# A change to a kernel

A Trainium2 kernel in raw Bass. Each change is traced through the code before it is run; then its result is given, and at the end why.

## The kernel

This version passes the check below. Parts that the changes do not touch are left out, as marked.

~~~python
from contextlib import ExitStack
import concourse.bass as bass
from concourse import mybir
from concourse.alu_op_type import AluOpType as ALU
ACT = mybir.ActivationFunctionType
F32 = mybir.dt.float32
AX_X = mybir.AxisListType.X
AX_XY = mybir.AxisListType.XY
P = 128
TOK = 49
ROW = 64
ROWS = ROW + TOK
IMAGES = 16
LANES = 2
STEPS = IMAGES // 2 // LANES
LARGE_STEPS = STEPS // 2
D = 192
DC = 96
PATCH = 768
KC = PATCH // P
HEADS = 12
PAIRS = HEADS // 2
DH = 64
DV = D // HEADS
DV1 = DV + 1
REL = 2 * TOK - 1
RAW = HEADS * REL
SHIFTED = RAW - (TOK - 1)
HID = 4 * D
HC = HID // P
CHUNK = 2
GROUPS = HC // CHUNK
EPS = 1e-5
EPS_ATTN = 1e-9
SCALE = DH ** -0.5
SCALE_FFN = DV ** -0.5
KEEP = (D, D // 2, D // 3)
ONES = DC
ATTN_LN = 3
FRONT_LN, BACK_LN = 3, 3
ROW_NAMES = ("tok_b", "ln2_g", "ln2_b", "bo", "gamma", "beta", "b_proj", "b_fc2")
COL6_NAMES = ("ln1_g", "ln1_b", "b_fc1")
COL2_NAMES = ("n1l_g", "n1l_b", "n1s_g", "n1s_b", "n2l_g", "n2l_b", "n2s_g", "n2s_b")
def vit_tower(nc, x, x_t, w_tok, w_q, w_qt, w_k, w_v, r_kernel, pos_t, w_o, w_qkv, w_proj, w_fc1, w_fc2,
              rows, cols6, cols2, gumbel, ident_in, out):
    with ExitStack() as ctx:
        def sb(name, shape):
            return ctx.enter_context(nc.sbuf_tensor(name, shape, F32))
        def sem(name):
            return ctx.enter_context(nc.semaphore(name))
        def lane_sb(name, shape):
            return [sb(f"{name}{w}", shape) for w in range(LANES)]
        def shared_sb(name, shape):
            whole = sb(name, [*shape[:-1], LANES * shape[-1]])
            tail = (slice(None),) * (len(shape) - 1)
            return whole, [whole[tail + (slice(w * shape[-1], (w + 1) * shape[-1]),)] for w in range(LANES)]
        def lane_sem(name):
            return [sem(f"{name}{w}") for w in range(LANES)]
        wtok = sb("wtok", [P, KC, D])
        wtok_mean = sb("wtok_mean", [P, D])
        wtok_c = sb("wtok_c", [P, KC, D])
        gain_768th = sb("gain_768th", [P, KC])
        wq = sb("wq", [DC + 1, 2, 384])
        wk = sb("wk", [DC + 1, 2, 384])
        wv = sb("wv", [DC + 1, 2, DC])
        wqt = sb("wqt", [P, PAIRS, DC + 1])
        rk = sb("rk", [DC, 2, PATCH])
        post = sb("post", [DC, 2, REL])
        rel = sb("rel", [P, PAIRS, REL])
        wrel = sb("wrel", [DC + 1, 2, PAIRS * REL])
        wo = sb("wo", [DC, 2, D])
        wqkv = sb("wqkv", [DC, 2, 3 * D])
        wproj = [sb("wproj_large", [DC, 2, D]), sb("wproj_small", [DC, 2, D])]
        w1 = sb("w1", [DC, 2, HID])
        w2 = sb("w2", [P, HC, D])
        w2_kept = [sb(f"w2_kept{v}", [P, HC, KEEP[v]]) for v in range(3)]
# ... lines 77 to 84 left out
        ident = sb("ident", [P, P + 2])
# ... lines 86 to 89 left out
        def c2(name):
            return col2[:, COL2_NAMES.index(name), :]
        def vec(name):
            return row[:, ROW_NAMES.index(name), :]
        def c6(name):
            return col6[:, COL6_NAMES.index(name), :]
        xt = lane_sb("xt", [P, PATCH])
        xT_first = lane_sb("xT_first", [P, KC, P])
        xT = lane_sb("xT", [P, KC, P])
        emb_mm = lane_sb("emb_mm", [P, D])
        emb = lane_sb("emb", [P, D])
        h = lane_sb("h", [P, D])
        qn = lane_sb("qn", [P, D])
        qn_bo = lane_sb("qn_bo", [P, D])
        h_beta = lane_sb("h_beta", [P, D])
        qnT_all, qnT = shared_sb("qnT", [DC + 1, 2, P])
        qw_all, qw = shared_sb("qw", [P, PAIRS, P])
        k1_all, k1 = shared_sb("k1", [P, PAIRS, P])
        v1 = lane_sb("v1", [P, 2, PAIRS, 2 * DV1])
        raw = lane_sb("raw", [P, RAW])
        posS = lane_sb("posS", [P, RAW])
        sc = lane_sb("sc", [P, HEADS * TOK])
        top = lane_sb("top", [P, HEADS])
        inv = lane_sb("inv", [P, HEADS])
# ... lines 114 to 138 left out
        scratch = [nc.dram_tensor(f"raw_scores{w}", [P, RAW], F32).ap() for w in range(LANES)]
        ps = [ctx.enter_context(nc.psum_tensor(f"ps{w}", [P, 4, 512], F32)) for w in range(LANES)]
# ... lines 141 to 152 left out
        rel_mm = sem("rel_mm")
        rel_ready = sem("rel_ready")
        setup_v = sem("setup_v")
        setup_p = sem("setup_p")
        dve_chain = sem("dve_chain")
# ... lines 158 to 160 left out
        xT_loaded = lane_sem("xT_loaded")
        tok_mm = lane_sem("tok_mm")
        emb_ready = lane_sem("emb_ready")
        h_ready = lane_sem("h_ready")
        qn_ready = lane_sem("qn_ready")
        qnT_mm = lane_sem("qnT_mm")
        qnT_ready = lane_sem("qnT_ready")
        q_mm = sem("q_mm")
        qw_ready = sem("qw_ready")
        k_mm = sem("k_mm")
        k_ready = sem("k_ready")
        pos_mm = lane_sem("pos_mm")
        raw_ready = lane_sem("raw_ready")
        raw_stored = lane_sem("raw_stored")
        pos_loaded = lane_sem("pos_loaded")
        score_mm = [lane_sem("score_mm_a"), lane_sem("score_mm_b")]
        sc_ready = [lane_sem("sc_ready_a"), lane_sem("sc_ready_b")]
# ... lines 178 to 188 left out
        front_var = lane_sem("front_var")
# ... lines 190 to 192 left out
        qn_bo_ready = lane_sem("qn_bo_ready")
# ... lines 194 to 210 left out
        gelu_ready = sem("gelu_ready")
        fc2_mm = lane_sem("fc2_mm")
        rest_ready = lane_sem("rest_ready")
        res_ready = lane_sem("res_ready")
        res_free = lane_sem("res_free")
        BOTH = LANES * 2 * TOK
        QK_BANKS = ((1, 2, 0), (0, 1, 2))
        MLP_BANKS = ((0, 1), (0, 2), (1, 1))
        FRONT = 3
        TOK_LOADED = 16 * 2
        WARM = ((0, 0, 4, 6, 4, 8, 2), (5, 6, 8, 6, 4, 8, 3), (5, 8, 18, 6, 4, 10, 3))
        EARLY = 16 * 3
        KEYS_LOADED = 16 * 2
        REL_LOADED = 16 * 5
        FFN_LOADED = 16 * 5
        ZEROED_V = 2
        def chunks(small):
            return [(v, c) for v in ((2, 1, 0) if small else (0,)) for c in range(0, HC, CHUNK)]
        def chunk_count(n, j, small):
            large = len(chunks(False))
            if not small:
                return n * large + (j + 1)
            per = len(chunks(True))
            return n * per + (LARGE_STEPS * (large - per) + j + 1)
        def blocks(ap):
            return ap.rearrange("p (x t) -> p x t", t=ROW)[:, :, 0:TOK]
        def valid(ap):
            return ap.rearrange("p (b t) -> p b t", b=2)[:, :, 0:TOK]
        def turned(ap):
            return ap.rearrange("p (c t) -> p c t", t=P)[:, :, 0:ROWS]
        block = ctx.enter_context(nc.Block())
        @block.sync
        def _(sp):
            def load_x(m, w):
                for b in range(2):
                    sp.dma_start(xt[w][b * ROW:b * ROW + TOK, :], x[m, w, b]).then_inc(x_loaded[w], 16)
            def shift(m):
                for w in lanes:
                    sp.wait_ge(raw_ready[w], 4 * m + 4)
                    sp.dma_start(scratch[w][0:ROW + TOK, :], raw[w][0:ROW + TOK, :]).then_inc(raw_stored[w], 16)
                for w in lanes:
                    sp.wait_ge(raw_stored[w], 16 * m + 16)
                    for b in range(2):
                        skewed = bass.AP(scratch[w].tensor, b * ROW * RAW + TOK - 1, [[RAW - 1, TOK], [1, SHIFTED]])
                        sp.dma_start(posS[w][b * ROW:b * ROW + TOK, 0:SHIFTED], skewed).then_inc(pos_loaded[w], 16)
            def refill(m, w):
                sp.wait_ge(h_ready[w], m)
                sp.dma_start(xT[w][:], x_t[m, w]).then_inc(xT_loaded[w], 16)
                load_x(m, w)
            def store(n, w):
                sp.wait_ge(res_ready[w], n + 2)
                for b in range(2):
                    sp.dma_start(out[n, w, b], res[w][b * ROW:b * ROW + TOK, :]).then_inc(res_free[w], 16)
            lanes = range(LANES)
            sp.dma_start(wtok[:], w_tok).then_inc(tok_loaded, 16)
            for w in lanes:
                sp.dma_start(xT_first[w][:], x_t[0, w]).then_inc(first_loaded[w], 16)
            for w in lanes:
                sp.wait_ge(xt_zeroed, w + 1)
                load_x(0, w)
            for dst, src in ((wqt, w_qt), (wq, w_q), (wk, w_k), (wv, w_v), (wo, w_o)):
                sp.dma_start(dst[:], src).then_inc(rel_loaded, 16)
            for w in lanes:
                sp.dma_start(xT[w][:], x_t[1, w]).then_inc(xT_loaded[w], 16)
            for dst, src in ((col2, cols2), (wqkv, w_qkv), (wproj[0], w_proj), (w1, w_fc1), (w2, w_fc2)):
                sp.dma_start(dst[:], src).then_inc(ffn_loaded, 16)
            sp.wait_ge(posS_zeroed, LANES)
            for w in lanes:
                sp.wait_ge(front_var[w], 1)
                load_x(1, w)
            shift(0)
# ... lines 282 to 294 left out
        def _(pool):
            chain = [0]
            def link(ins):
                chain[0] += 1
                ins.then_inc(pool_chain, 1)
                pool.wait_ge(pool_chain, chain[0])
            def restart():
                pool.sem_clear(pool_chain)
                chain[0] = 0
# ... lines 304 to 317 left out
            def rsqrt(m, w, i):
# ... lines 319 to 321 left out
                pool.tensor_tensor(rstd[w][:, i, 0:1], var_eps[w][:, i, 0:1], minus_half[:, 0:1],
                                   ALU.pow).then_inc(done, 1)
            def rsqrt_twice(m, w, i):
                var, done = moment(m, w, i)
                pool.tensor_tensor(var_eps[w][:, i, 0:1], var, pool_eps[:, 0:1], ALU.add)
                link(pool.tensor_scalar(var_eps[w][:, i, 1:2], var, 1.0 + EPS, EPS * EPS, ALU.mult, ALU.add))
                pool.tensor_tensor(rstd[w][:, i, :], var_eps[w][:, i, :], minus_half[:], ALU.pow).then_inc(done, 1)
            def front_a(m):
                for i in (1, 2):
                    for w in lanes:
                        rsqrt(m, w, i)
            def front_b(m):
                for w in lanes:
                    pool.wait_ge(h_ready[w], m + 1)
                    pool.tensor_tensor(h_beta[w][:], h[w][:], vec("beta"), ALU.add).then_inc(h_beta_ready[w], 1)
                    pool.wait_ge(qn_ready[w], m + 1)
                    pool.tensor_tensor(qn_bo[w][:], qn[w][:], vec("bo"), ALU.add).then_inc(qn_bo_ready[w], 1)
            def step(n, small, ahead):
                restart()
                for w in lanes:
                    rsqrt(n, w, 3)
                    rsqrt_twice(n, w, 4)
                for w in lanes:
                    pool.wait_ge(f_ready[w], n + 1)
                    pool.tensor_tensor(f_b[w][:], f[w][:], bproj_small[:] if small else vec("b_proj"),
                                       ALU.add).then_inc(f_b_ready[w], 1)
                if ahead:
                    front_b(n + 1)
                for w in lanes:
                    rsqrt(n, w, 5)
                if not small:
                    for w in lanes:
                        rsqrt(n + 2, w, 0)
                    front_a(n + 2)
                for w in lanes:
                    pool.wait_ge(f2_ready[w], n + 1)
                    link(pool.tensor_tensor(rest[w][:], h1[w][:], f2[w][:], ALU.add))
                    pool.tensor_tensor(rest_b[w][:], rest[w][:], b2_small[:] if small else vec("b_fc2"),
                                       ALU.add).then_inc(rest_ready[w], 1)
            def small_setup():
                restart()
                def times(dst, src, g):
                    link(pool.tensor_scalar(dst, src, g, 1.0, ALU.mult, ALU.mult))
# ... lines 365 to 398 left out
        def _(act):
            lanes = range(LANES)
            def zero_psum(w):
                act.activation(ps[w][:].rearrange("p b c -> p (b c)"), pool_zero[:].to_broadcast([P, 4 * 512]),
                               ACT.Copy).then_inc(zeroed_a, 1)
# ... lines 404 to 408 left out
            for dst, src in ((row, bass.AP(rows.tensor, 0, [[0, P], [D, len(ROW_NAMES)], [1, D]])),
                             (ident, ident_in), (gum, bass.AP(gumbel.tensor, 0, [[0, P], [1, 3]]))):
                act.dma_start(dst[:], src).then_inc(early_loaded, 16)
            zero_psum(1)
            def transposed_probs(n, w, a):
                act.wait_ge(pT_mm[a][w], n + 1)
                act.activation(probT[w][:, 0:3, 0:ROWS], turned(ps[w][:, 0, 0:384]), ACT.Copy).then_inc(pT_ready_act[a][w], 1)
            def exp_scores(n, w, a):
                act.wait_ge(sc_ready[a][w], n + 1)
                if a == 0:
                    dst = prob[w][:, :, :, 0:TOK].rearrange("p m r t -> p r m t")
                    src = sc[w][:].rearrange("p (r m t) -> p r m t", r=2, t=TOK)
                else:
                    dst = prob[w][:, :, :, 0:TOK].rearrange("p m r t -> p (m r) t")
                    src = sc[w][:].rearrange("p (n t) -> p n t", t=TOK)
                act.activation(dst, src, ACT.Exp).then_inc(prob_ready[a][w], 1)
            def transposed_av(n, w, a):
                act.wait_ge(avT_mm[a][w], n + 1)
                act.activation(avT[w][:, :, 0:ROWS], turned(ps[w][0:DC, 1, 0:2 * P]), ACT.Copy).then_inc(avT_ready[a][w], 1)
            def affine_columns(n, w, done, dst, gain, shift, ready, of):
                act.wait_ge(done[w], n + 1)
                for c in of:
                    last = act.activation(dst[w][:, c, 0:ROWS], ps[w][0:DC, 1, c * P:c * P + ROWS], ACT.Identity,
                                          scale=gain[:, c:c + 1], bias=shift[:, c:c + 1])
                last.then_inc(ready[w], 1)
            def front_embed(m, bank=FRONT, of=range(LANES)):
                for w in of:
                    act.wait_ge(tok_mm[w], m + 1)
                    act.activation(emb_mm[w][:], ps[w][:, bank, 0:D], ACT.Copy).then_inc(emb_ready[w], 1)
            def front_queries(m):
                for w in lanes:
                    act.wait_ge(qnT_mm[w], m + 1)
                    act.activation(qnT[w][0:DC, :, 0:ROWS], turned(ps[w][0:DC, FRONT, 0:2 * P]), ACT.Copy).then_inc(qnT_ready[w], 1)
            def raw_scores(m, g):
                for w in lanes:
                    act.wait_ge(pos_mm[w], 4 * m + (g + 1))
                    act.activation(raw[w][:, g * 3 * REL:(g + 1) * 3 * REL], ps[w][:, FRONT, 0:3 * REL],
                                   ACT.Copy).then_inc(raw_ready[w], 1)
            def step(n, small, ahead):
                size = "s" if small else "l"
                for i in range(3):
                    act.wait_ge(k_mm, 3 * n + (i + 1))
                    act.activation(blocks(k1_all[:, 2 * i:2 * i + 2, :].rearrange("p m t -> p (m t)")),
                                   ps[1][:, QK_BANKS[1][i], 0:2 * BOTH].rearrange("p (x t) -> p x t", t=TOK),
                                   ACT.Copy).then_inc(k_ready, 1)
                for w in lanes:
                    exp_scores(n, w, 0)
                    if not small:
                        front_embed(n + 2, of=(w,))
                    transposed_probs(n, w, 0)
                for w in lanes:
                    transposed_av(n, w, 0)
                if ahead:
                    front_queries(n + 1)
                    raw_scores(n + 1, 0)
                    raw_scores(n + 1, 1)
                    raw_scores(n + 1, 2)
                for w in lanes:
                    affine_columns(n, w, nT_mm, nT, c2(f"n1{size}_g"), c2(f"n1{size}_b"), nT_ready, (0, 1))
                for w in lanes:
                    exp_scores(n, w, 1)
                    transposed_probs(n, w, 1)
                for w in lanes:
                    transposed_av(n, w, 1)
                act.activation(table_in[:], pool_zero[:], ACT.Gelu)
                if ahead:
                    raw_scores(n + 1, 3)
                for w in lanes:
                    affine_columns(n, w, n2T_mm, n2T, c2(f"n2{size}_g"), c2(f"n2{size}_b"), n2T_ready, (0,))
                for j, (v, c) in enumerate(chunks(small)):
                    act.wait_ge(fc1_mm, chunk_count(n, j, small))
                    w, bank = MLP_BANKS[j % GROUPS]
                    for i in range(CHUNK):
                        last = act.activation(
                            blocks(hid_all[:, j, i, :]),
                            ps[w][:, bank, i * BOTH:(i + 1) * BOTH].rearrange("p (x t) -> p x t", t=TOK),
                            ACT.Gelu, bias=c6("b_fc1")[:, c + i:c + i + 1])
                    last.then_inc(gelu_ready, 1)
            act.wait_ge(rel_mm, 1)
            for r in range(2):
                last = act.activation(rel[:, 3 * r:3 * r + 3, :], ps[1][:, r, 0:3 * REL], ACT.Copy)
            last.then_inc(rel_ready, 1)
            front_embed(0)
            act.wait_ge(rel_mm, 2)
            for r in range(2):
                for c in range(2):
                    last = act.activation(wrel[:, c, :].rearrange("p (m r t) -> p m r t", r=2, t=REL)[:, :, r, :],
                                          ps[r][0:DC + 1, c, 0:3 * REL].rearrange("p (m t) -> p m t", t=REL),
                                          ACT.Copy, scale=SCALE)
            last.then_inc(rel_ready, 1)
            front_queries(0)
            front_embed(1, bank=2)
            for g in range(4):
                raw_scores(0, g)
            act.wait_ge(ffn_loaded, FFN_LOADED)
            act.wait_ge(zeroed_p, 1)
            with act.Fori(0, LARGE_STEPS) as n:
                step(n, False, True)
# ... lines 507 to 509 left out
        def _(dve):
            lanes = range(LANES)
            chain = [0]
            def link(ins):
                chain[0] += 1
                ins.then_inc(dve_chain, 1)
                dve.wait_ge(dve_chain, chain[0])
            def restart():
                dve.sem_clear(dve_chain)
                chain[0] = 0
# ... lines 520 to 525 left out
            dve.wait_ge(tok_loaded, TOK_LOADED)
            dve.tensor_scalar(gain_768th[:], c6("ln1_g"), 1.0 / PATCH, None, ALU.mult).then_inc(setup_v, 1)
            for w in lanes:
                dve.memset(res[w][:, 0:DC], 0.0).then_inc(res_free[w], 32)
                dve.memset(res[w][:, DC:D], 0.0).then_inc(res_ready[w], 1)
                dve.memset(posS[w][:], 0.0).then_inc(posS_zeroed, 1)
                dve.memset(qnT[w][ONES:ONES + 1, :, :], 1.0)
                dve.memset(inv[w][:], 1.0)
            def fold():
                dve.wait_ge(setup_mm, 1)
                link(dve.tensor_copy(wtok_mean[:], ps[0][:, 0, 0:D]))
                for c in range(KC):
                    last = dve.scalar_tensor_tensor(out=wtok_c[:, c, :], in0=wtok[:, c, :], scalar=c6("ln1_g")[:, c:c + 1],
                                                    in1=wtok_mean[:], op0=ALU.mult, op1=ALU.subtract)
                last.then_inc(setup_v, 1)
                dve.wait_ge(setup_mm, 2)
                dve.wait_ge(early_loaded, EARLY)
                dve.tensor_tensor(tok_bias[:], ps[0][:, 1, 0:D], vec("tok_b"), ALU.add).then_inc(bias_read, 1)
                dve.wait_ge(bias_read, 1)
            def moments(w, i, src):
# ... lines 546 to 552 left out
            def mean(w, i):
                return mv[w][:, i, 0:1]
            def inv_dev(w, i, twice=0):
                return rstd[w][:, i, twice:twice + 1]
            def rstd_done(m, w, i):
                if i < FRONT_LN:
                    dve.wait_ge(front_rstd[w], m * FRONT_LN + (i + 1))
                else:
                    dve.wait_ge(back_rstd[w], m * BACK_LN + (i - FRONT_LN + 1))
            def normalise(m, w, i, src, dst, twice=0):
                rstd_done(m, w, i)
                return dve.tensor_scalar(dst, src, mean(w, i), inv_dev(w, i, twice), ALU.subtract, ALU.mult)
            def normalise_affine(m, w, i, src, gain, shift, dst):
                centre(m, w, i, src, gain)
                return scale_shift(m, w, i, shift, dst)
# ... lines 568 to 574 left out
            def scale_shift(m, w, i, shift, dst):
                rstd_done(m, w, i)
                return dve.scalar_tensor_tensor(out=dst, in0=yc[w][:], scalar=inv_dev(w, i), in1=shift,
                                                op0=ALU.mult, op1=ALU.add)
            def per_head(ap):
                return ap.unsqueeze(2).to_broadcast([P, HEADS, TOK])
# ... lines 581 to 604 left out
            def values(n, w, a):
                dst = (v1, v2)[a][w]
                dve.wait_ge(v_mm[a][w], n + 1)
                for r in range(2):
                    rows_ = slice(r * ROW, (r + 1) * ROW)
                    o = dst[rows_, :, :, r * DV1:r * DV1 + DV]
                    i = ps[w][rows_, 0, 0:D].rearrange("p (b m d) -> p b m d", b=2, d=DV)
                    last = dve.tensor_copy(o, i)
                last.then_inc(v_ready[a][w], 1)
            def transposed_probs(n, w, a):
                dve.wait_ge(pT_mm[a][w], n + 1)
                dve.tensor_copy(probT[w][:, 3:6, 0:ROWS], turned(ps[w][:, 1, 0:384])).then_inc(
                    pT_ready_dve[a][w], 1)
# ... lines 618 to 633 left out
            def hidden(n, w):
                dve.wait_ge(h_beta_ready[w], n + 1)
                scale_shift(n, w, 3, h_beta[w][:], h1[w][:]).then_inc(h1_ready[w], 1)
                dve.wait_ge(h1_ready[w], n + 1)
                moments(w, 4, h1[w][:])
            def twice_normalised(n, w):
                normalise(n, w, 4, h1[w][:], nr[w][:], twice=1).then_inc(nr_ready[w], 1)
            def once_normalised(n, w):
                normalise(n, w, 4, h1[w][:], f[w][:]).then_inc(f_ready[w], 1)
            def second_chunk(n, w, size):
                dve.wait_ge(n2T_mm[w], n + 1)
                dve.tensor_scalar(n2T[w][:, 1, 0:ROWS], ps[w][0:DC, 0, 0:ROWS], c2(f"n2{size}_g")[:, 1:2],
                                  c2(f"n2{size}_b")[:, 1:2], ALU.mult, ALU.add).then_inc(n2T_ready_dve[w], 1)
            def front_patch(m, w):
                dve.wait_ge(x_loaded[w], 32 * m + 32)
                moments(w, 0, xt[w][:])
            def front_embed(m):
                for w in lanes:
                    dve.wait_ge(emb_ready[w], m + 1)
                    rstd_done(m, w, 0)
                    link(dve.scalar_tensor_tensor(out=emb[w][:], in0=emb_mm[w][:], scalar=inv_dev(w, 0),
                                                  in1=tok_bias[:], op0=ALU.mult, op1=ALU.add))
                    moments(w, 1, emb[w][:])
            def front_h(m, first=False):
                for w in lanes:
                    if not first:
                        dve.wait_ge(h_beta_ready[w], m)
                    normalise_affine(m, w, 1, emb[w][:], vec("ln2_g"), vec("ln2_b"), h[w][:]).then_inc(h_ready[w], 1)
                    dve.wait_ge(h_ready[w], m + 1)
                    moments(w, 2, h[w][:])
            def front_query(m, first=False):
                for w in lanes:
                    if not first:
                        dve.wait_ge(qn_bo_ready[w], m)
                        dve.wait_ge(qnT_mm[w], m)
                    normalise(m, w, 2, h[w][:], qn[w][:]).then_inc(qn_ready[w], 1)
            def step(n, small, ahead):
                size = "s" if small else "l"
                restart()
                for i in range(3):
                    dve.wait_ge(q_mm, 3 * n + (i + 1))
                    dve.tensor_scalar(blocks(qw_all[:, 2 * i:2 * i + 2, :].rearrange("p m t -> p (m t)")),
                                      ps[0][:, QK_BANKS[0][i], 0:2 * BOTH].rearrange("p (x t) -> p x t", t=TOK),
                                      SCALE, None, ALU.mult).then_inc(qw_ready, 1)
                for w in lanes:
                    values(n, w, 0)
                for w in lanes:
                    softmax_front(n, w, 0)
                transposed_probs(n, 0, 0)
                attended(n, 0, 0)
# ... lines 684 to 693 left out
                for w in lanes:
                    dve.wait_ge(q2_mm[w], n + 1)
                    dve.tensor_scalar(q2[w][:].rearrange("p c (b t) -> p c b t", b=2)[:, :, :, 0:TOK],
                                      ps[w][0:DC, 2, 0:4 * TOK].rearrange("p (c b t) -> p c b t", c=2, b=2),
                                      SCALE_FFN, None, ALU.mult).then_inc(q2_ready[w], 1)
                    dve.wait_ge(k2_mm[w], n + 1)
                    for r in range(2):
# ... lines 701 to 751 left out
        def _(pe):
            lanes = range(LANES)
            def chunk_each(src, w):
                for c in range(2):
                    last = pe.transpose(ps[w][0:DC, 1 - c, 0:ROWS], src[w][0:ROWS, c * DC:(c + 1) * DC],
                                        ident[0:ROWS, 0:ROWS])
                return last
            def features(src, w):
                def into(bank):
                    for c in range(2):
                        last = pe.transpose(ps[w][0:DC, bank, c * P:c * P + ROWS], src[w][0:ROWS, c * DC:(c + 1) * DC],
                                            ident[0:ROWS, 0:ROWS])
                    return last
                return into
            def every_other(weights, r):
                return weights.rearrange("p (m r d) -> p m r d", r=2, d=DV)[:, :, r, :]
            def tokens(srcT, w, c):
                return valid(srcT[w][:, c, :])
# ... lines 770 to 788 left out
                def turn():
                    pe.wait_ge(av_ready[a][w], n + 1)
                    features(av, w)(1).then_inc(avT_mm[a][w], 1)
# ... lines 792 to 798 left out
            def stay_warm(count, w, bank):
                for i in range(count):
                    pe.matmul(ps[w][:, bank, 0:P], ident[:, 0:P], ident[:, 0:P], start=True, stop=True)
            def run_back(n, a, weights, between, fill=False, warm=(0, 0)):
                ahead_, behind = (back(n, w, a, weights) for w in lanes)
                def embed(w):
                    if fill:
                        front_embed(xT, xT_loaded, 16 * n + 32, FRONT, (w,))
# ... lines 807 to 829 left out
                behind[3]()
            def front_embed(src, loaded, count, bank, of=range(LANES)):
                for w in of:
                    pe.wait_ge(loaded[w], count)
                    for c in range(KC):
                        last = pe.matmul(ps[w][:, bank, 0:D], src[w][:, c, :], wtok_c[:, c, :],
                                         start=(c == 0), stop=(c == KC - 1))
                    last.then_inc(tok_mm[w], 1)
            def front_queries(m, of=range(LANES)):
                for w in of:
                    pe.wait_ge(qn_ready[w], m + 1)
                    features(qn, w)(FRONT).then_inc(qnT_mm[w], 1)
            def all_read(read, count):
                for w in lanes:
                    pe.wait_ge(read[w], count)
            def front_scores(m, g, of=range(LANES)):
                for w in of:
                    if g == 0:
                        pe.wait_ge(qnT_ready[w], m + 1)
                    else:
                        pe.wait_ge(raw_ready[w], 4 * m + g)
                    pe.matmul(ps[w][0:ROWS, FRONT, 0:3 * REL], qnT[w][:, g // 2, 0:ROWS],
                              wrel[:, g // 2, (g % 2) * 3 * REL:(g % 2 + 1) * 3 * REL],
                              start=True, stop=True).then_inc(pos_mm[w], 1)
            def fc1(n, j, v, c, small):
                if j == 0:
# ... lines 856 to 883 left out
            def step(n, small, ahead):
                def queries_between(w):
                    if ahead:
                        if not small:
                            pe.wait_ge(emb_ready[w], n + 3)
                        front_queries(n + 1, (w,))
                def scores_between(w):
                    if ahead:
                        front_scores(n + 1, 3, (w,))
                for w, weights, done in ((0, wq, q_mm), (1, wk, k_mm)):
                    for m in range(PAIRS):
                        bank = QK_BANKS[w][m // 2]
                        if m % 2 == 0 and bank == 0:
                            pe.wait_ge(res_ready[w], n + 1)
                        last = pe.matmul(ps[w][:, bank, (m % 2) * BOTH:(m % 2 + 1) * BOTH],
                                         weights[:, m // 3, (m % 3) * P:(m % 3 + 1) * P],
                                         blocks(qnT_all[:, m // 3, :]), start=True, stop=True)
                        if m % 2 == 1:
                            last.then_inc(done, 1)
                for w in lanes:
                    if w == 0:
                        pe.wait_ge(qw_ready, 3 * n + 3)
                    else:
                        pe.wait_ge(qw_ready, 3 * n + 3)
                        pe.wait_ge(k_ready, 3 * n + 3)
                    for b in range(2):
                        for r in range(2):
                            for c in range(2):
                                last = pe.matmul(ps[w][r * ROW:r * ROW + TOK, 0, b * DC + c * 48:b * DC + (c + 1) * 48],
                                                 qnT[w][:, c, b * ROW:b * ROW + TOK], every_other(wv[:, c, :], r),
                                                 start=True, stop=True)
                    last.then_inc(v_mm[0][w], 1)
                for w in lanes:
                    for m in range(PAIRS):
                        for b in range(2):
                            cols = slice(b * ROW, b * ROW + TOK)
                            for r in range(2):
                                half = slice(r * DH, (r + 1) * DH)
                                last = pe.matmul(ps[w][b * ROW:b * ROW + TOK, 1 + r, m * TOK:(m + 1) * TOK],
                                                 qw[w][half, m, cols], k1[w][half, m, cols], start=True, stop=True)
                    last.then_inc(score_mm[0][w], 1)
                warm = WARM[0 if not small else 1 if ahead else 2]
                all_read(raw_ready, 4 * n + 4)
                run_back(n, 0, wo, queries_between, fill=not small, warm=warm[0:2])
                if ahead:
                    front_scores(n + 1, 0)
# ... lines 930 to 932 left out
                def turn_norm(w):
                    pe.wait_ge(nr_ready[w], n + 1)
                    features(nr, w)(1).then_inc(nT_mm[w], 1)
                turn_norm(0)
                stay_warm(warm[6], 0, 2)
# ... lines 938 to 993 left out
            for m in range(PAIRS):
                for c in range(2):
                    last = pe.matmul(ps[1][:, m // 3, (m % 3) * REL:(m % 3 + 1) * REL], rk[:, c, m * P:(m + 1) * P],
                                     post[:, c, :], start=(c == 0), stop=(c == 1))
            last.then_inc(rel_mm, 1)
            pe.wait_ge(setup_v, 2)
            front_embed(xT_first, first_loaded, 16, FRONT)
            pe.wait_ge(rel_loaded, REL_LOADED)
            pe.wait_ge(rel_ready, 1)
            pe.wait_ge(bias_read, 1)
            for m in range(PAIRS):
                for r in range(2):
                    half = slice(r * DH, (r + 1) * DH)
                    last = pe.matmul(ps[r][0:DC + 1, m // 3, (m % 3) * REL:(m % 3 + 1) * REL], wqt[half, m, :],
                                     rel[half, m, :], start=True, stop=True)
            last.then_inc(rel_mm, 1)
            front_embed(xT, xT_loaded, 16, 2)
            pe.wait_ge(rel_ready, 2)
            pe.wait_ge(early_loaded, EARLY)
            pe.wait_ge(zeroed_p, 1)
            all_read(emb_ready, 1)
            front_queries(0)
            for g in range(4):
                front_scores(0, g)
            all_read(emb_ready, 2)
            pe.wait_ge(ffn_loaded, FFN_LOADED)
            with pe.Fori(0, LARGE_STEPS) as n:
                step(n, False, True)
            pe.wait_ge(setup_p, 1)
            step(LARGE_STEPS, True, True)
            step(LARGE_STEPS + 1, True, False)
def _chunked(w, rows):
    return w.reshape(-1, rows, w.shape[-1]).transpose(1, 0, 2)
def kernel(**inputs):
# ... lines 1028 to 1030 left out
    g = {k: np.asarray(v) for k, v in inputs.items()}
    side = g["x"].shape[-1] // 16
    patches = g["x"].reshape(IMAGES, 3, side, 16, side, 16).transpose(0, 2, 4, 3, 5, 1)
    patches = patches.reshape(STEPS, LANES, 2, TOK, KC, P)
    patches_t = np.zeros((STEPS, LANES, P, KC, 2, ROW), np.float32)
    patches_t[..., 0:TOK] = patches.transpose(0, 1, 5, 4, 2, 3)
    w_qt = np.zeros((HEADS, DH, DC + 1), np.float32)
    for n in range(HEADS):
        group, at = n // 3, (n // 3 % 2) * 48
        w_qt[n, :, at:at + 48] = g["L0_attn_Wq"][group][:, (n % 3) * DH:(n % 3 + 1) * DH].T
        w_qt[n, :, ONES] = g["L0_attn_r_r_bias"][n]
    def grouped(weights, bias):
        w = np.zeros((DC + 1, 2, 2 * weights.shape[-1]), np.float32)
        for k in range(4):
            r, c = k % 2 * 48, k % 2 * weights.shape[-1]
            w[r:r + 48, k // 2, c:c + weights.shape[-1]] = weights[k]
        w[ONES] = bias.reshape(2, -1)
        return w
    parity = np.zeros((P, 2), np.float32)
    for r in range(2):
        parity.reshape(P // 32, 2, DV, 2)[:, r, :, r] = 1.0
    columns = {"ln1_g": g["L0_tok_ln1_g"], "ln1_b": g["L0_tok_ln1_b"], "b_fc1": g["L0_ffn_b_fc1"]}
    vectors = {"tok_b": "L0_tok_b", "ln2_g": "L0_tok_ln2_g", "ln2_b": "L0_tok_ln2_b",
               "bo": "L0_attn_bo", "gamma": "L0_attn_gamma", "beta": "L0_attn_beta",
               "b_proj": "L0_ffn_b_proj", "b_fc2": "L0_ffn_b_fc2"}
    positions = g["L0_attn_position_embeds"][1:REL + 1].T
    w_qkv = g["L0_ffn_w_qkv"].reshape(D, 3, PAIRS // 2, 2, 2 * DV)
    w_qkv = np.concatenate([w_qkv[:, 0:2].transpose(0, 1, 3, 2, 4).reshape(D, 2 * D), w_qkv[:, 2].reshape(D, D)], axis=1)
    arrays = {
        "x": patches.reshape(STEPS, LANES, 2, TOK, PATCH),
        "x_t": patches_t.reshape(STEPS, LANES, P, KC, P),
        "w_qt": w_qt.reshape(PAIRS, P, DC + 1).transpose(1, 0, 2),
        "w_tok": _chunked(g["L0_tok_W"].T, P),
        "w_q": grouped(g["L0_attn_Wq"], g["L0_attn_r_w_bias"]),
        "w_k": grouped(g["L0_attn_Wk"], g["L0_attn_bk"]),
        "w_v": grouped(g["L0_attn_Wv"], g["L0_attn_bv"]),
        "r_kernel": _chunked(g["L0_attn_r_kernel"].reshape(D, PATCH), DC),
        "pos_t": _chunked(positions, DC),
        "w_o": _chunked(g["L0_attn_Wo"], DC),
        "w_qkv": _chunked(w_qkv, DC),
        "w_proj": _chunked(g["L0_ffn_w_proj"], DC),
        "w_fc1": _chunked(g["L0_ffn_w_fc1"], DC),
        "w_fc2": _chunked(g["L0_ffn_w_fc2"], P),
        "rows": np.stack([g[vectors[k]] for k in ROW_NAMES]),
        "cols6": np.stack([columns[k].reshape(6, P).T for k in COL6_NAMES], axis=1),
# ... lines 1076 to 1081 left out
    for name, a in arrays.items():
        a = np.ascontiguousarray(a)
        feeds[f"{name}_dram"] = a
        args[name] = nc.dram_tensor(f"{name}_dram", a.shape, mybir.dt.from_np(a.dtype), kind="ExternalInput").ap()
    args["out"] = nc.dram_tensor("out_dram", (STEPS, LANES, 2, TOK, D), F32, kind="ExternalOutput").ap()
# ... lines 1087 to 1090 left out
~~~

## The check

Each version is built for the chip and then run in the instruction-level simulator with its race detector on. The run must end, and the outputs must be finite and agree with the reference within bounds. A version can fail by a data race, a semaphore race, a deadlock, NaN or inf, wrong values, a read of memory that it has not written, or a refusal by the build. The simulator fills memory that was never written with NaN and refuses most reads of bytes that still belong to an earlier tile. The race detector takes semaphore waits and drains, with what follows from them, as order. Queue order serves between TensorE's matmuls and transposes, except in the row-tile case below; on another engine it does not order a compute instruction's write after an earlier compute instruction's read, whatever the distance. It also counts as data races, when nothing orders them, two engines on one PSUM bank and 32-partition quadrant, reads included; two matmuls from different row tiles of one tiling mode into one bank and quadrant; and two Pool instructions in which different Q7 cores both read or both write the same 16 partitions, the cores being counted from each operand's start partition. A wait on an engine's compute instruction covers its earlier compute instructions. Most reads of SBUF or PSUM bytes last written under another tensor's name are refused, padding included.

## Change 1, to the kernel above

~~~diff
--- before.py
+++ after.py
@@ -35,13 +35,14 @@
 SCALE = DH ** -0.5
 SCALE_FFN = DV ** -0.5
 KEEP = (D, D // 2, D // 3)
-ONES = DC
+FEAT = D // 4
+WIDE = ROW + FEAT + 1
 ATTN_LN = 3
 FRONT_LN, BACK_LN = 3, 3
 ROW_NAMES = ("tok_b", "ln2_g", "ln2_b", "bo", "gamma", "beta", "b_proj", "b_fc2")
 COL6_NAMES = ("ln1_g", "ln1_b", "b_fc1")
 COL2_NAMES = ("n1l_g", "n1l_b", "n1s_g", "n1s_b", "n2l_g", "n2l_b", "n2s_g", "n2s_b")
-def vit_tower(nc, x, x_t, w_tok, w_q, w_qt, w_k, w_v, r_kernel, pos_t, w_o, w_qkv, w_proj, w_fc1, w_fc2,
+def vit_tower(nc, x, x_t, w_tok, w_qc, w_qt, w_kt, w_v, r_kernel, pos_t, w_o, w_qkv, w_proj, w_fc1, w_fc2,
               rows, cols6, cols2, gumbel, ident_in, out):
     with ExitStack() as ctx:
         def sb(name, shape):
@@ -60,14 +61,15 @@
         wtok_mean = sb("wtok_mean", [P, D])
         wtok_c = sb("wtok_c", [P, KC, D])
         gain_768th = sb("gain_768th", [P, KC])
-        wq = sb("wq", [DC + 1, 2, 384])
-        wk = sb("wk", [DC + 1, 2, 384])
-        wv = sb("wv", [DC + 1, 2, DC])
-        wqt = sb("wqt", [P, PAIRS, DC + 1])
+        wqc = sb("wqc", [P, PAIRS, WIDE])
+        wqt = sb("wqt", [P, PAIRS, WIDE])
+        wkt = sb("wkt", [P, PAIRS, ROW])
+        wqk = sb("wqk", [WIDE, PAIRS, P])
+        wv = sb("wv", [WIDE, 2, DC])
         rk = sb("rk", [DC, 2, PATCH])
         post = sb("post", [DC, 2, REL])
         rel = sb("rel", [P, PAIRS, REL])
-        wrel = sb("wrel", [DC + 1, 2, PAIRS * REL])
+        wrel = sb("wrel", [WIDE, 2, PAIRS * REL])
         wo = sb("wo", [DC, 2, D])
         wqkv = sb("wqkv", [DC, 2, 3 * D])
         wproj = [sb("wproj_large", [DC, 2, D]), sb("wproj_small", [DC, 2, D])]
@@ -99,12 +101,11 @@
         emb_mm = lane_sb("emb_mm", [P, D])
         emb = lane_sb("emb", [P, D])
         h = lane_sb("h", [P, D])
-        qn = lane_sb("qn", [P, D])
+        qn = lane_sb("qn", [P, 4, ROW])
         qn_bo = lane_sb("qn_bo", [P, D])
         h_beta = lane_sb("h_beta", [P, D])
-        qnT_all, qnT = shared_sb("qnT", [DC + 1, 2, P])
+        qnT_all, qnT = shared_sb("qnT", [WIDE, 2, P])
         qw_all, qw = shared_sb("qw", [P, PAIRS, P])
-        k1_all, k1 = shared_sb("k1", [P, PAIRS, P])
         v1 = lane_sb("v1", [P, 2, PAIRS, 2 * DV1])
         raw = lane_sb("raw", [P, RAW])
         posS = lane_sb("posS", [P, RAW])
@@ -167,8 +168,6 @@
         qnT_ready = lane_sem("qnT_ready")
         q_mm = sem("q_mm")
         qw_ready = sem("qw_ready")
-        k_mm = sem("k_mm")
-        k_ready = sem("k_ready")
         pos_mm = lane_sem("pos_mm")
         raw_ready = lane_sem("raw_ready")
         raw_stored = lane_sem("raw_stored")
@@ -214,7 +213,7 @@
         res_ready = lane_sem("res_ready")
         res_free = lane_sem("res_free")
         BOTH = LANES * 2 * TOK
-        QK_BANKS = ((1, 2, 0), (0, 1, 2))
+        Q_BANKS = (1, 2, 0)
         MLP_BANKS = ((0, 1), (0, 2), (1, 1))
         FRONT = 3
         TOK_LOADED = 16 * 2
@@ -268,7 +267,7 @@
             for w in lanes:
                 sp.wait_ge(xt_zeroed, w + 1)
                 load_x(0, w)
-            for dst, src in ((wqt, w_qt), (wq, w_q), (wk, w_k), (wv, w_v), (wo, w_o)):
+            for dst, src in ((wqt, w_qt), (wqc, w_qc), (wkt, w_kt), (wv, w_v), (wo, w_o)):
                 sp.dma_start(dst[:], src).then_inc(rel_loaded, 16)
             for w in lanes:
                 sp.dma_start(xT[w][:], x_t[1, w]).then_inc(xT_loaded[w], 16)
@@ -335,7 +334,8 @@
                     pool.wait_ge(h_ready[w], m + 1)
                     pool.tensor_tensor(h_beta[w][:], h[w][:], vec("beta"), ALU.add).then_inc(h_beta_ready[w], 1)
                     pool.wait_ge(qn_ready[w], m + 1)
-                    pool.tensor_tensor(qn_bo[w][:], qn[w][:], vec("bo"), ALU.add).then_inc(qn_bo_ready[w], 1)
+                    pool.tensor_tensor(qn_bo[w][:].rearrange("p (g d) -> p g d", g=4), qn[w][:, :, 0:FEAT],
+                                       vec("bo").rearrange("p (g d) -> p g d", g=4), ALU.add).then_inc(qn_bo_ready[w], 1)
             def step(n, small, ahead):
                 restart()
                 for w in lanes:
@@ -431,14 +431,14 @@
                     last = act.activation(dst[w][:, c, 0:ROWS], ps[w][0:DC, 1, c * P:c * P + ROWS], ACT.Identity,
                                           scale=gain[:, c:c + 1], bias=shift[:, c:c + 1])
                 last.then_inc(ready[w], 1)
-            def front_embed(m, bank=FRONT, of=range(LANES)):
+            def front_embed(m, of=range(LANES)):
                 for w in of:
                     act.wait_ge(tok_mm[w], m + 1)
-                    act.activation(emb_mm[w][:], ps[w][:, bank, 0:D], ACT.Copy).then_inc(emb_ready[w], 1)
+                    act.activation(emb_mm[w][:], ps[w][:, FRONT, 0:D], ACT.Copy).then_inc(emb_ready[w], 1)
             def front_queries(m):
                 for w in lanes:
                     act.wait_ge(qnT_mm[w], m + 1)
-                    act.activation(qnT[w][0:DC, :, 0:ROWS], turned(ps[w][0:DC, FRONT, 0:2 * P]), ACT.Copy).then_inc(qnT_ready[w], 1)
+                    act.activation(qnT[w][:, :, 0:ROWS], turned(ps[w][0:WIDE, FRONT, 0:2 * P]), ACT.Copy).then_inc(qnT_ready[w], 1)
             def raw_scores(m, g):
                 for w in lanes:
                     act.wait_ge(pos_mm[w], 4 * m + (g + 1))
@@ -446,11 +446,6 @@
                                    ACT.Copy).then_inc(raw_ready[w], 1)
             def step(n, small, ahead):
                 size = "s" if small else "l"
-                for i in range(3):
-                    act.wait_ge(k_mm, 3 * n + (i + 1))
-                    act.activation(blocks(k1_all[:, 2 * i:2 * i + 2, :].rearrange("p m t -> p (m t)")),
-                                   ps[1][:, QK_BANKS[1][i], 0:2 * BOTH].rearrange("p (x t) -> p x t", t=TOK),
-                                   ACT.Copy).then_inc(k_ready, 1)
                 for w in lanes:
                     exp_scores(n, w, 0)
                     if not small:
@@ -493,11 +488,17 @@
             for r in range(2):
                 for c in range(2):
                     last = act.activation(wrel[:, c, :].rearrange("p (m r t) -> p m r t", r=2, t=REL)[:, :, r, :],
-                                          ps[r][0:DC + 1, c, 0:3 * REL].rearrange("p (m t) -> p m t", t=REL),
+                                          ps[r][0:WIDE, c, 0:3 * REL].rearrange("p (m t) -> p m t", t=REL),
                                           ACT.Copy, scale=SCALE)
             last.then_inc(rel_ready, 1)
+            act.wait_ge(rel_mm, 3)
+            for r in range(2):
+                last = act.activation(wqk[:, :, r * ROW:(r + 1) * ROW],
+                                      ps[r][0:WIDE, 2, 0:PAIRS * ROW].rearrange("p (m t) -> p m t", t=ROW),
+                                      ACT.Copy, scale=SCALE)
+            last.then_inc(rel_ready, 1)
+            front_embed(1)
             front_queries(0)
-            front_embed(1, bank=2)
             for g in range(4):
                 raw_scores(0, g)
             act.wait_ge(ffn_loaded, FFN_LOADED)
@@ -529,7 +530,8 @@
                 dve.memset(res[w][:, 0:DC], 0.0).then_inc(res_free[w], 32)
                 dve.memset(res[w][:, DC:D], 0.0).then_inc(res_ready[w], 1)
                 dve.memset(posS[w][:], 0.0).then_inc(posS_zeroed, 1)
-                dve.memset(qnT[w][ONES:ONES + 1, :, :], 1.0)
+                dve.memset(qn[w][:, :, FEAT:FEAT + 1], 1.0)
+                dve.memset(qn[w][:, :, FEAT + 1:ROW], 0.0)
                 dve.memset(inv[w][:], 1.0)
             def fold():
                 dve.wait_ge(setup_mm, 1)
@@ -666,15 +668,16 @@
                     if not first:
                         dve.wait_ge(qn_bo_ready[w], m)
                         dve.wait_ge(qnT_mm[w], m)
-                    normalise(m, w, 2, h[w][:], qn[w][:]).then_inc(qn_ready[w], 1)
+                    normalise(m, w, 2, h[w][:].rearrange("p (g d) -> p g d", g=4),
+                              qn[w][:, :, 0:FEAT]).then_inc(qn_ready[w], 1)
             def step(n, small, ahead):
                 size = "s" if small else "l"
                 restart()
                 for i in range(3):
                     dve.wait_ge(q_mm, 3 * n + (i + 1))
-                    dve.tensor_scalar(blocks(qw_all[:, 2 * i:2 * i + 2, :].rearrange("p m t -> p (m t)")),
-                                      ps[0][:, QK_BANKS[0][i], 0:2 * BOTH].rearrange("p (x t) -> p x t", t=TOK),
-                                      SCALE, None, ALU.mult).then_inc(qw_ready, 1)
+                    dve.tensor_copy(blocks(qw_all[:, 2 * i:2 * i + 2, :].rearrange("p m t -> p (m t)")),
+                                    ps[0][:, Q_BANKS[i], 0:2 * BOTH].rearrange("p (x t) -> p x t",
+                                                                               t=TOK)).then_inc(qw_ready, 1)
                 for w in lanes:
                     values(n, w, 0)
                 for w in lanes:
@@ -838,7 +841,11 @@
             def front_queries(m, of=range(LANES)):
                 for w in of:
                     pe.wait_ge(qn_ready[w], m + 1)
-                    features(qn, w)(FRONT).then_inc(qnT_mm[w], 1)
+                    for c in range(2):
+                        last = pe.transpose(ps[w][0:WIDE, FRONT, c * P:c * P + ROWS],
+                                            qn[w][0:ROWS, :, :].rearrange("p g d -> p (g d)")[:, c * P:c * P + WIDE],
+                                            ident[0:ROWS, 0:ROWS])
+                    last.then_inc(qnT_mm[w], 1)
             def all_read(read, count):
                 for w in lanes:
                     pe.wait_ge(read[w], count)
@@ -890,22 +897,19 @@
                 def scores_between(w):
                     if ahead:
                         front_scores(n + 1, 3, (w,))
-                for w, weights, done in ((0, wq, q_mm), (1, wk, k_mm)):
-                    for m in range(PAIRS):
-                        bank = QK_BANKS[w][m // 2]
-                        if m % 2 == 0 and bank == 0:
-                            pe.wait_ge(res_ready[w], n + 1)
-                        last = pe.matmul(ps[w][:, bank, (m % 2) * BOTH:(m % 2 + 1) * BOTH],
-                                         weights[:, m // 3, (m % 3) * P:(m % 3 + 1) * P],
-                                         blocks(qnT_all[:, m // 3, :]), start=True, stop=True)
-                        if m % 2 == 1:
-                            last.then_inc(done, 1)
-                for w in lanes:
+                for m in range(PAIRS):
+                    bank = Q_BANKS[m // 2]
+                    if m % 2 == 0 and bank == 0:
+                        pe.wait_ge(res_ready[0], n + 1)
+                    last = pe.matmul(ps[0][:, bank, (m % 2) * BOTH:(m % 2 + 1) * BOTH], wqk[:, m, :],
+                                     blocks(qnT_all[:, m // 3, :]), start=True, stop=True)
+                    if m % 2 == 1:
+                        last.then_inc(q_mm, 1)
+                for w in (1, 0):
                     if w == 0:
                         pe.wait_ge(qw_ready, 3 * n + 3)
                     else:
-                        pe.wait_ge(qw_ready, 3 * n + 3)
-                        pe.wait_ge(k_ready, 3 * n + 3)
+                        pe.wait_ge(res_ready[1], n + 1)
                     for b in range(2):
                         for r in range(2):
                             for c in range(2):
@@ -918,9 +922,10 @@
                         for b in range(2):
                             cols = slice(b * ROW, b * ROW + TOK)
                             for r in range(2):
-                                half = slice(r * DH, (r + 1) * DH)
+                                half = slice(r * ROW, r * ROW + FEAT + 1)
                                 last = pe.matmul(ps[w][b * ROW:b * ROW + TOK, 1 + r, m * TOK:(m + 1) * TOK],
-                                                 qw[w][half, m, cols], k1[w][half, m, cols], start=True, stop=True)
+                                                 qw[w][half, m, cols], qnT[w][half, m // 3, cols],
+                                                 start=True, stop=True)
                     last.then_inc(score_mm[0][w], 1)
                 warm = WARM[0 if not small else 1 if ahead else 2]
                 all_read(raw_ready, 4 * n + 4)
@@ -1004,18 +1009,26 @@
             for m in range(PAIRS):
                 for r in range(2):
                     half = slice(r * DH, (r + 1) * DH)
-                    last = pe.matmul(ps[r][0:DC + 1, m // 3, (m % 3) * REL:(m % 3 + 1) * REL], wqt[half, m, :],
+                    last = pe.matmul(ps[r][0:WIDE, m // 3, (m % 3) * REL:(m % 3 + 1) * REL], wqt[half, m, :],
                                      rel[half, m, :], start=True, stop=True)
             last.then_inc(rel_mm, 1)
-            front_embed(xT, xT_loaded, 16, 2)
+            for m in range(PAIRS):
+                for r in range(2):
+                    half = slice(r * DH, (r + 1) * DH)
+                    last = pe.matmul(ps[r][0:WIDE, 2, m * ROW:(m + 1) * ROW], wqc[half, m, :], wkt[half, m, :],
+                                     start=True, stop=True)
+            last.then_inc(rel_mm, 1)
+            all_read(emb_ready, 1)
+            front_embed(xT, xT_loaded, 16, FRONT)
             pe.wait_ge(rel_ready, 2)
             pe.wait_ge(early_loaded, EARLY)
             pe.wait_ge(zeroed_p, 1)
-            all_read(emb_ready, 1)
-            front_queries(0)
+            for w in lanes:
+                pe.wait_ge(emb_ready[w], 2)
+                front_queries(0, (w,))
             for g in range(4):
                 front_scores(0, g)
-            all_read(emb_ready, 2)
+            pe.wait_ge(rel_ready, 3)
             pe.wait_ge(ffn_loaded, FFN_LOADED)
             with pe.Fori(0, LARGE_STEPS) as n:
                 step(n, False, True)
@@ -1034,18 +1047,25 @@
     patches = patches.reshape(STEPS, LANES, 2, TOK, KC, P)
     patches_t = np.zeros((STEPS, LANES, P, KC, 2, ROW), np.float32)
     patches_t[..., 0:TOK] = patches.transpose(0, 1, 5, 4, 2, 3)
-    w_qt = np.zeros((HEADS, DH, DC + 1), np.float32)
-    for n in range(HEADS):
-        group, at = n // 3, (n // 3 % 2) * 48
-        w_qt[n, :, at:at + 48] = g["L0_attn_Wq"][group][:, (n % 3) * DH:(n % 3 + 1) * DH].T
-        w_qt[n, :, ONES] = g["L0_attn_r_r_bias"][n]
-    def grouped(weights, bias):
-        w = np.zeros((DC + 1, 2, 2 * weights.shape[-1]), np.float32)
-        for k in range(4):
-            r, c = k % 2 * 48, k % 2 * weights.shape[-1]
-            w[r:r + 48, k // 2, c:c + weights.shape[-1]] = weights[k]
-        w[ONES] = bias.reshape(2, -1)
+    order = [6 * (m // 3) + 3 * r + m % 3 for m in range(PAIRS) for r in range(2)]
+    def by_head(weights, bias):
+        w = np.zeros((HEADS, DH, ROW), np.float32)
+        for n, head in enumerate(order):
+            w[n, :, 0:FEAT] = weights[head // 3][:, head % 3 * DH:(head % 3 + 1) * DH].T
+            w[n, :, FEAT] = bias[head]
         return w
+    def query_side(bias):
+        w = np.zeros((PAIRS, 2, DH, 2, ROW), np.float32)
+        for n, head in enumerate(by_head(g["L0_attn_Wq"], bias)):
+            w[n // 2, n % 2, :, n % 2] = head
+        return w.reshape(PAIRS, P, 2 * ROW)[:, :, 0:WIDE].transpose(1, 0, 2)
+    w_kt = by_head(g["L0_attn_Wk"], g["L0_attn_bk"].reshape(HEADS, DH))
+    w_v = np.zeros((2, ROW, 2, HEADS // 2, DV), np.float32)
+    for n, head in enumerate(order):
+        cols = slice(head % 3 * DV, (head % 3 + 1) * DV)
+        w_v[n % 2, 0:FEAT, n // 6, n % 6] = g["L0_attn_Wv"][head // 3][:, cols]
+        w_v[n % 2, FEAT, n // 6, n % 6] = g["L0_attn_bv"].reshape(HEADS, DV)[head]
+    w_o = g["L0_attn_Wo"].reshape(HEADS, DV, D)[order].reshape(D, D)
     parity = np.zeros((P, 2), np.float32)
     for r in range(2):
         parity.reshape(P // 32, 2, DV, 2)[:, r, :, r] = 1.0
@@ -1059,14 +1079,14 @@
     arrays = {
         "x": patches.reshape(STEPS, LANES, 2, TOK, PATCH),
         "x_t": patches_t.reshape(STEPS, LANES, P, KC, P),
-        "w_qt": w_qt.reshape(PAIRS, P, DC + 1).transpose(1, 0, 2),
+        "w_qc": query_side(g["L0_attn_r_w_bias"]),
+        "w_qt": query_side(g["L0_attn_r_r_bias"]),
         "w_tok": _chunked(g["L0_tok_W"].T, P),
-        "w_q": grouped(g["L0_attn_Wq"], g["L0_attn_r_w_bias"]),
-        "w_k": grouped(g["L0_attn_Wk"], g["L0_attn_bk"]),
-        "w_v": grouped(g["L0_attn_Wv"], g["L0_attn_bv"]),
-        "r_kernel": _chunked(g["L0_attn_r_kernel"].reshape(D, PATCH), DC),
+        "w_kt": w_kt.reshape(PAIRS, P, ROW).transpose(1, 0, 2),
+        "w_v": w_v.reshape(2 * ROW, 2, DC)[0:WIDE],
+        "r_kernel": _chunked(g["L0_attn_r_kernel"][:, order].reshape(D, PATCH), DC),
         "pos_t": _chunked(positions, DC),
-        "w_o": _chunked(g["L0_attn_Wo"], DC),
+        "w_o": _chunked(w_o, DC),
         "w_qkv": _chunked(w_qkv, DC),
         "w_proj": _chunked(g["L0_ffn_w_proj"], DC),
         "w_fc1": _chunked(g["L0_ffn_w_fc1"], DC),
~~~

### Trace

1. Hunks in order.
 - Constants: `ONES` goes; `FEAT` = 48, `WIDE` = 64+48+1 = 113.
 - Buffers: `wq`/`wk` become `wqc`, `wkt` and a computed `wqk` [113, 6, 128]; `wqt`, `wv`, `wrel`, `qnT` widen to 113; `qn` becomes [P, 4, 64]; `k1` goes.
 - Semaphores: `k_mm`, `k_ready` go. `Q_BANKS` = (1, 2, 0).
 - SP: the five `rel_loaded` DMAs carry the new names.
 - Pool: `qn_bo` reads `qn[w][:, :, 0:FEAT]`.
 - ACT: `front_embed` always reads bank `FRONT`; `front_queries` copies 113 partitions; the key copies go; a wait for `rel_mm` 3 and two `wqk` copies are added; `front_embed(1)` moves ahead of `front_queries(0)`.
 - DVE: memsets of the `qn` pads; `normalise` into the padded view; a copy instead of a scale for `qw`.
 - PE: wide transposes; query matmuls with `wqk`; lane 1 values first; scores against `qnT`; twelve new setup matmuls in bank 2; the second embed moves to `FRONT`.
 - Host: head order, `w_qc`, `w_qt`, `w_kt`, `w_v`, `w_o`, `r_kernel` are rearranged.

2. Does the host layout agree with the device? `order` for n = 2m+r is 6*(m//3)+3r+m%3. For m=0, r=1 it is head 3, group 1; for m=4, r=0 it is head 7, group 2; for m=5, r=1 it is head 11, group 3. The group is 2*(m//3)+r, which lies in `qnT` chunk m//3 at partitions 64r to 64r+47. `w_v[n % 2, ..., n // 6, n % 6]` puts the head at chunk m//3, column position 2*(m%3)+r, as `every_other` reads it. `r_kernel` and `w_o` carry the same permutation. The layout agrees, given that `r_kernel` has heads on axis 1 and the query biases have heads on axis 0, which the former indexing and reshapes suggest.

3. Does `qn` feed the transposes fully? Flat columns 0:113 and 128:241 hold features, a one at 48 or 112 within the chunk, and zeros at 49:64. The pads come from DVE memsets before the `normalise` that increments `qn_ready`; PE waits for `qn_ready`, covering those earlier writes. ACT then fills all 113 partitions of `qnT`, columns 0:113. `blocks` reads 0:49 and 64:113 of each lane. Every read byte has a writer.

4. Is the folded score right? `wqk[f, m, 64r+e]` = SCALE times the sum over d of `wqc[d, m, f]*wkt[d, m, e]`. The query matmul gives `qw` on 128 partitions. Scores contract e = 0..48 of `qw` with `qnT` at partitions 64r to 64r+48; e = 48 meets the one and supplies the key bias. SCALE is applied once, so the DVE copy is consistent. Both operands start at partition 0 or 64; r selects bank 1 or 2, so two row tiles do not share a bank.

5. Setup PSUM. The twelve new matmuls write `ps[r][0:WIDE, 2, ...]`, 6*64 = 384 fp32, within one bank; r=0 and r=1 go to different tensors. PE has passed `rel_loaded` 80 (five DMAs) and `rel_ready` 1. ACT waits for `rel_mm` 3 to read bank 2; PE waits for `rel_ready` 3 before the loop. The last `rel_ready` value, formerly 2, is now 3 and matches its three increments.

6. Bank `FRONT` in setup. PE: `all_read(emb_ready, 1)`, second embed into `FRONT`, then `pe.wait_ge(emb_ready[w], 2)` and the transposes. ACT: `front_embed(0)`, the `wrel` and `wqk` copies, `front_embed(1)`, `front_queries(0)`. ACT's read of each embed precedes the next PE write. No cycle appears: `front_embed(1)` needs `tok_mm` 2, which needs only `emb_ready` 1 and earlier values. The bank is ordered.

7. Does moving ACT's `front_embed(1)` forward harm its destination? It writes `emb_mm[w][:]`, the same single buffer that `front_embed(0)` wrote. The reader of image pair 0 is DVE: `dve.wait_ge(emb_ready[w], m + 1)`, `rstd_done(m, w, 0)`, then `scalar_tensor_tensor(... in0=emb_mm[w][:] ... in1=tok_bias[:] ...)`. For m=0 that read must finish before ACT writes for m=1.
 Formerly ACT ran `front_queries(0)` first. That waits for `qnT_mm` 1, which PE raises after `qn_ready` 1, which DVE raises after the embed read, the h and the query normalisation. This ordered the read before the write in both lanes.
 Now the write stands before that wait. Its own wait is `act.wait_ge(tok_mm[w], 2)`.

8. Can `tok_mm` 2 imply DVE's read by another route? Its PE predecessors in the printed lines are `setup_v` 2, `first_loaded`, `rel_loaded`, `rel_ready` 1, `bias_read` 1, `emb_ready` 1 and `xT_loaded[w]` 16. `setup_v` 2 and `bias_read` 1 come from DVE's `fold`; `bias_read` is on the instruction that writes `tok_bias`. The embed reads `tok_bias`, so it must follow that instruction and neither count covers it. `xT_loaded` 16 is the initial DMA of `x_t[1, w]`, issued before any `h_ready` wait. `emb_ready` 1 is ACT's own copy, the event that merely permits the DVE read. ACT's waits on `rel_mm` 2 and 3 reach back to the same PE events.
 DVE's setup call order is partly left out, but no increment among those predecessors can follow the embed read. The read also waits for Pool's rstd, which can delay it further. Hence the DVE read of `emb_mm[w]` for m=0 and the ACT write for m=1 are unordered in both lanes. The Trainium skill's architecture page describes engines as independent streams synchronised only through semaphores, so nothing else supplies the order.

9. Remaining places. In `step`, lane 1 values wait for `res_ready[1]`, lane 0 for `qw_ready` 3n+3, before any score reads `qw`; n=0 gives 3, n=1 gives 6, and the last step n=3 follows the same formula. The removed `k_ready` wait guarded only `k1` and its PSUM banks, now unused for keys. `qnT` is overwritten by ACT only after `qnT_mm`, raised by PE after the scores; PE completes matmuls in program order. Pool's strided `qn` view reads features only, and DVE waits for `qn_bo_ready` before rewriting them.

10. Weighing. The arithmetic, layouts, banks and counts close. One fault remains, independent of timing for a detector that needs semaphore order: the write-after-read on `emb_mm` in setup. If the write truly lands first, pair 0 would also take the wrong embedding, but the unordered accesses are met first. The forecast is a data race.

Verdict before the run: it fails with a data race (chance of passing: 6 in 100).

### Result

The version failed with a data race.

~~~text
RaceCondition: Single-core race (core 0)
WRITE(emb_mm0) without proper synchronization with prior op READ(emb_mm0) which is DVE instruction #34, but this WRITE is only synchronized with DVE instructions through #27.
Prior Instruction I-849 : DVE TensorScalarPtr wait:S[front_rstd0]>=1 out=[dt.float32@emb0_set:[[192, 128], [1, 192]]] in=[dt.float32@emb_mm0_set:[[192, 128], [1, 192]], dt.float32@rstd0_set:[[12, 128], [1, 1]], dt.float32@tok_bias_set:[[192, 128], [1, 192]]] op0=AluOpType.mult reverse0=False op1=AluOpType.add reverse1=False apply_transpose=False is_tensor_scalar_addr=False is_scalar_tensor_tensor=True is_tensor_tensor_scan=False negate_second_output=False  update:S[dve_chain]++1
Current Instruction I-533 : ACT Activation wait:S[tok_mm0]>=2 out=[dt.float32@emb_mm0_set:[[192, 128], [1, 192]]] in=[dt.float32@ps0_set+1536:[[2048, 128], [1, 192]], 0, 1, 0] func=ActivationFunctionType.Copy  update:S[emb_ready0]++1
~~~

## Trying a fix

Step 7 found this: the WRITE is ACT's `front_embed(1)`, waiting only for `tok_mm0` 2; the READ, DVE instruction #34, is lane 0's `scalar_tensor_tensor` for m=0. As step 8 found, the counts reach DVE only through #27. ACT must wait for a DVE increment behind that read.

~~~diff
--- before.py
+++ after.py
@@ -498,4 +498,6 @@
                                       ACT.Copy, scale=SCALE)
             last.then_inc(rel_ready, 1)
+            for w in lanes:
+                act.wait_ge(h_ready[w], 1)
             front_embed(1)
             front_queries(0)
~~~

`h_ready[w]` 1 is raised by `front_h(0)`, which consumes the embed, so it covers the read in each lane. No cycle should arise: in the kernel before the change `qn_ready` 1, and so `h_ready` 1, already came before `emb_ready` 2. Moving `front_embed(1)` behind `front_queries(0)` would deadlock, since PE's transposes wait for `emb_ready` 2. The remaining risk is a second fault in the new layout or banks, which the early race hid. Chance of passing: 85 in 100.

The patched version passed the check.

The run confirms that waiting for `h_ready[w]` 1 closes the race; the patched version was not run on a chip. It is a cure: DVE raises that count behind its read. DVE's setup calls stand in left-out lines, so this order is taken from the data: `front_h(0)` uses the `emb[w]` that the reading instruction writes. It orders a little more than the read needs, since ACT also waits for h, and lane 0's copy waits for lane 1. It gives up that overlap, but `front_embed(1)` stays ahead of `front_queries(0)`. The lines serve both lanes, though only lane 0 was named.

## Why change 1 failed

The rule is that a write must be ordered after the last read of the old value; a count showing that the new value is ready does not by itself give that order. It comes from the check, and from the Trainium skill's architecture page, where engines run in parallel.

Before the change, `front_queries(0)` gave the order as a by-product, through `qnT_mm` and `qn_ready`.

On a chip. The skill's architecture page calls unsynchronised access to one memory a real hazard. DVE's wait for Pool's rstd can delay the read, and image pair 0 would then take pair 1's embedding (not run).

The trace in hindsight. The forecast was right. Steps 7 and 8 decided it: the first found the lost order, the second shut the other routes. Step 8 rested partly on DVE setup order that is left out, and step 2 on input axes that are not printed; step 9 did not look at the left-out parts of `run_back`. The patched version's pass supports the layout, bank and count findings of steps 2 to 6 and 9 in the checker. Lane 1's race was never reported by itself.

To carry over. When a change moves a producer's second write to a single buffer ahead of another wait, check whether that wait was what ordered the earlier consumer's read; a count showing that new input is ready does not by itself show that the old value was read.
